# A change to a kernel

A Trainium2 kernel in raw Bass. Each change is traced through the code before it is run; then its result is given, and at the end why.

## The inputs

From the reference program:

~~~python
kernel_name = 'mk_cond_resid_d4_seqx_r8_71c83c'
~~~

The reference program's inputs, by name, type and shape:

~~~text
x: float32 [128, 32, 256]
itok_B_1_198: int32 [128]
itok_Bx257_0_4111: int32 [128, 257]
itok_B_37_3939: int32 [128]
itok_B_0_7: int32 [128]
itok_B_0_6: int32 [128]
L0_cond_weights: float32 [200, 32, 32]
L1_cond_Wq: float32 [256, 256]
L1_cond_Wk: float32 [128, 256]
L1_cond_Wv: float32 [128, 256]
L1_cond_Wo: float32 [256, 256]
L1_cond_q_norm_scale: float32 [32]
L1_cond_k_norm_scale: float32 [32]
L1_cond_k_blocks: float32 [4112, 4, 16, 32]
L1_cond_v_blocks: float32 [4112, 4, 16, 32]
L2_cond_weights: float32 [8, 32, 32]
L3_cond_W: float32 [256, 256]
L3_cond_A: float32 [8, 16, 256]
L3_cond_Bm: float32 [8, 256, 16]
L3_cond_scalings: float32 [8]
~~~

## The kernel

This version passes the check below. Parts that the changes do not touch are left out, as marked.

~~~python
import math
from contextlib import ExitStack
import concourse.bass as bass
from concourse import mybir
def cond_resid_kernel(
    nc, x, cond, table, kvlen, subj, adapt, w0, wq, wk, wv, wo, qscale, kscale, k_blocks, v_blocks, w2, w3, a3, b3, s3, out
):
    f32, bf16, i32 = mybir.dt.float32, mybir.dt.bfloat16, mybir.dt.int32
    ALU = mybir.AluOpType
    ACT = mybir.ActivationFunctionType
    AX = mybir.AxisListType
    B, C, T = x.shape
    NBLK = table.shape[1]
    POOL_BLOCKS, G, BLOCK, HD = k_blocks.shape
    H = wq.shape[0] // HD
    HPG = H // G
    KVD = G * HD
    WINDOW = 128
    W = 11
    WP = 12
    KEYS = W * BLOCK
    GB = 8
    ROWS = GB * W
    NG = B // GB
    TB = 128 // C
    NT = B // TB
    NS = (C + BLOCK - 2) // BLOCK + 1
    NW = NS * B
    HB = BLOCK // 2
    HK = HB * W
    NA, RANK = a3.shape[0], a3.shape[1]
    SCALE = 256.0 ** -0.5
    EPS = 1e-6
    SKIP = 16384.0
    DROP = 1048576.0
    NEG = -1e30
    HALF = HD // 2
# ... lines 38 to 41 left out
    q_d = nc.dram_tensor("q_spill", [NT, 128, T], f32, kind="Internal").ap()
    v_d = nc.dram_tensor("values_by_group", [NG, ROWS * BLOCK, KVD], f32, kind="Internal").ap()
    x1_d = nc.dram_tensor("x1_spill", [NT, 128, T], f32, kind="Internal").ap()
    w0_d = nc.dram_tensor("w0_picked", [B, C * C], f32, kind="Internal").ap()
    w2_d = nc.dram_tensor("w2_picked", [B, C * C], f32, kind="Internal").ap()
    new_d = nc.dram_tensor("written_blocks", [NW * BLOCK, 2 * KVD], f32, kind="Internal").ap()
# ... lines 48 to 50 left out
    with ctx:
        def sb(name, shape, dt=f32):
            return ctx.enter_context(nc.sbuf_tensor(name, shape, dt))
        def sem(name):
            return ctx.enter_context(nc.semaphore(name))
# ... lines 56 to 61 left out
        pex = proom[:, 0:G * KEYS].rearrange("p (g k) -> p g k", g=G)
        troom = sb("pT_room", [128, 2 * 2 * HPG * 128])
        pT = troom[0:HK, :].rearrange("p (g c r) -> p g c r", g=G, c=2)
# ... lines 65 to 87 left out
        ident = sb("ident", [128, 128])
# ... lines 89 to 92 left out
        keypos = sb("keypos", [128, KEYS])
# ... lines 94 to 100 left out
        mask_sel = sb("mask_sel", [128, 2, 128], bf16)
# ... lines 102 to 136 left out
        spread = sb("spread", [128, 3, 128])
# ... lines 138 to 140 left out
        tok_hi = sb("tok_hi", [128, NT])
        tok_lo = sb("tok_lo", [128, NT])
# ... lines 143 to 161 left out
        rms = sb("rms", [128, 2, 3, H])
        qr = [sb(f"qr{i}", [128, T]) for i in range(2)]
        qT = [sb(f"qT{i}", [128, GB, HPG, C]) for i in range(2)]
        pen_hi = sb("pen_hi", [128, KEYS])
        pen = [sb(f"pen{i}", [128, KEYS], bf16) for i in range(2)]
        nmax = sb("nmax", [128, 2, G])
        rsum = sb("rsum", [128, 2, G])
        rrec = sb("rrec", [128, 2, G])
        rrep = sb("rrep", [128, 2, G * HD])
        norm = [sb(f"norm{i}", [128, TB * HPG * C]) for i in range(2)]
        ps_u = [ctx.enter_context(nc.psum_tensor(f"score_banks{i}", [128, 2, 512], f32)) for i in range(2)]
        ps = [ps_u[i // 2][:, i % 2, :] for i in range(4)] + [
            ctx.enter_context(nc.psum_tensor(f"bank{i}", [128, 512], f32)) for i in range(4, 8)]
        ps_o, ps_m = ps[5], [ps[6], ps[7], ps[4]]
        NORM_AT = TB * HPG * C
        s_len, s_tab, s_cond, s_subj, s_adapt = (sem(n) for n in ("len_in", "table_in", "cond_in", "subj_in", "adapt_in"))
        s_gain, s_scal = sem("gain_in"), sem("scal_in")
# ... lines 179 to 199 left out
        s_order = [sem(f"old_reordered{i}") for i in range(2)]
# ... lines 201 to 206 left out
        s_qk, s_max, s_exp, s_rec, s_rrep, s_pt, s_ptc, s_pv = (
            sem(n) for n in ("qk_done", "max_done", "exp_done", "rec_done", "rec_spread", "p_turned", "pT_copied", "pv_done"))
        s_nt, s_ntc = sem("norm_turned"), sem("norm_copied")
        s_oc, s_pen1, s_pen, s_qrd = (sem(n) for n in ("oT_copied", "pen_half", "pen_ready", "q_roped"))
        s_full = [sem(f"misc_full{i}") for i in range(3)]
        s_empty = [sem(f"misc_empty{i}") for i in range(3)]
        block = ctx.enter_context(nc.Block())
        mark = {}
        cmark_iota, cmark_ones, cmark_bd, cmark_masks = 5, 6, 7, 10
        cmark_all = cmark_masks + 4 + HALF
        PREP = {1: [("k0", None)], 2: [("k1", None)], 3: [("k2", None), ("qT", 0)], 5: [("k3", None)], 7: [("qT", 1)]}
        FIRST_PREP = {0: [("qT", 0)], 1: [("qT", 1)], 2: [("k0", None)], 3: [("k1", None)], 4: [("k2", None)],
                      5: [("k3", None)]}
        ROTATE = {0: 0, 4: 1}
        FIN = {1: ("x2", 5), 2: ("x3", 6), 3: ("xa", 7), 0: ("x4", 8)}
        LAST = 4 * (NT - 1) + 9
        BANK = {"x4": 0, "x3": 0, "qT": 0, "x2": 1, "xa": 1, "k0": 2, "k1": 2, "k2": 2, "k3": 2}
        def fin_step(k):
            kind, lag = FIN[k % 4]
            n = (k - lag) // 4
            return [(kind, n)] if 0 <= n < NT else []
        def prep_steps(k):
            grp, table = k // 8 + 1, PREP if k >= 0 else FIRST_PREP
            if not 0 <= grp < NG:
                return []
            return [(kind, grp if u is None else 2 * grp + u) for kind, u in table.get(k % 8, [])]
        def rotated_tiles(k):
            grp = k // 8 + 1
            return [2 * grp + ROTATE[k % 8]] if 1 <= grp < NG and k % 8 in ROTATE else []
        place = {}
        served = [0, 0, 0]
        for k in range(-8, LAST + 1):
            for step in fin_step(k) + prep_steps(k):
                bank = BANK[step[0]]
                place[step] = (bank, served[bank])
                served[bank] += 1
        PER_LOOP = [12, 8, 8]
        LOOPS = B // 16 - 2
        EARLY = 3
        ROPE = 6
        def rope_of_pair(pair):
            return pair + {12: 1}.get(pair, 2) if isinstance(pair, int) and pair >= 12 else pair
        def rope_of_tile(tile):
            return 12 + 2 * tile if isinstance(tile, int) and tile < 2 else NT // 2 + tile
        def misc(step, it):
            bank, before = place[step]
            return bank, before + PER_LOOP[bank] * it
        def await_bank(eng, step, it):
            bank, before = misc(step, it)
            if not isinstance(before, int) or before > 0:
                eng.wait_ge(s_empty[bank], before)
        def await_step(eng, step, it):
            bank, before = misc(step, it)
            eng.wait_ge(s_full[bank], before + 1)
        def await_copied(eng, step, it):
            bank, before = misc(step, it)
            eng.wait_ge(s_empty[bank], before + 1)
        def await_keys(eng, grp, it):
            last = {place[(f"k{i}", grp)][0]: (f"k{i}", grp) for i in range(4)}
            for step in last.values():
                await_copied(eng, step, it)
        def reordered_piece(i, which, piece):
            at = slice(4 * piece, 4 * piece + 4)
            return (new[i][0:ROWS, at, which, :].rearrange("p o (g d) -> p g o d", g=G),
                    old[i][0:ROWS, which, :].rearrange("p (g o d) -> p g o d", g=G, o=BLOCK)[:, :, at, :])
        def pieces_in_slot(k, by_slot):
            if k in (0, 1):
                return 0, (2 * k, 2 * k + 1)
            kk = k + EARLY
            if k < 6 or kk // 8 + 2 >= NG:
                return 0, ()
            return kk // 8 % 2, by_slot.get(k % 8, ())
        def await_refill(eng, k, it):
            kk = max(k, 0) + EARLY
            i, fills = kk // 8 % 2, it + kk // 16 + 1
            eng.wait_ge(s_gold[i], 32 * fills + 32)
            await_keys(eng, kk // 8, it)
            eng.wait_ge(s_vst[i], 16 * fills)
        def run_slots(eng, slot):
            for k in range(-8, 8):
                slot(0, k)
            with eng.Fori(0, LOOPS) as it:
                for k in range(8, 24):
                    slot(it, k)
            for k in range(8 + 16 * LOOPS, LAST + 1):
                slot(0, k)
        @block.vector
        def _(dve):
            v = nc.vector
            done = [0]
            def put(ins):
                done[0] += 1
                ins.then_inc(s_dset, 1)
            def settled():
                dve.wait_ge(s_dset, done[0])
# ... lines 302 to 382 left out
            BIG = 12582912.0
            TWO_PI = 2.0 * math.pi
# ... lines 385 to 387 left out
            PI = 3.1415925
# ... lines 389 to 451 left out
            def tables(which):
                for dst, of, by, lo in ((ctab[:, which, :, 0:HALF], 0, gain, 0), (ctab[:, which, :, HALF:], 0, gain, HALF),
                                        (stab[:, which, :, 0:HALF], 1, ngain, HALF), (stab[:, which, :, HALF:], 1, gain, 0)):
                    put(v.tensor_tensor(dst, trig[:, of, :, :], by[:, which, lo:lo + HALF].unsqueeze(1).broadcast_to([128, NT, HALF]),
                                        ALU.mult))
# ... lines 457 to 469 left out
                def shaped(ap):
                    return ap.rearrange("p (a h d) -> p a h d", a=outer, d=HD)
                def cut(ap, lo, hi):
                    return ap[:, :, :, lo:hi]
                def over_heads(ap, lo, hi):
                    one = ap[:, :, lo:hi].unsqueeze(2) if ap.shape[1] == outer else ap[:, :, lo:hi].unsqueeze(1)
                    return one.broadcast_to([128, outer, inner, hi - lo])
# ... lines 477 to 495 left out
            def scale_by_rstd(dst, dst_sem, index, i):
                outer, inner = dst.shape[1:3]
                dve.wait_ge(s_rope, ROPE * index + ROPE)
                dve.wait_ge(s_rstd, index + 1)
                per_head = rms[:, i, 2, :].rearrange("p (a h) -> p a h", a=outer).unsqueeze(3).broadcast_to([128, outer, inner, HD])
                v.tensor_tensor(dst, rp[:, 3 + i, :].rearrange("p (a h d) -> p a h d", a=outer, d=HD), per_head, ALU.mult).then_inc(dst_sem, 1)
            def look_up_half(it, h):
                at = bass.ds(6 * it + h // 2, 1)
                at_blk = bass.ds(NS + 6 * it + h // 2, 1)
                if h > 0:
                    dve.wait_ge(s_look, 12 * it + h)
                if h % 2 == 0:
                    v.scalar_tensor_tensor(pick[:, :], iota[:, 0:NBLK], slots[:, at_blk], tab[:, :], ALU.is_equal, ALU.mult,
                                           accum_out=blk[:, at_blk]).then_inc(s_look, 1)
                else:
                    v.scalar_tensor_tensor(hjunk[:, :], wrow[:, :], blk[:, at_blk], crow[:, :], ALU.is_equal, ALU.mult,
                                           accum_out=hits[:, at]).then_inc(s_look, 1)
            def parity_of_pair(it, p):
                return rope_of_pair(4 * it + p) % 2 if isinstance(it, int) else p % 2
            def keys_of(p):
                return kv[:, 2 * (p % 4):2 * (p % 4) + 2, 0:KVD].rearrange("p a (h d) -> p a h d", d=HD)
            def rotate_keys(it, p, look=None):
                tile0 = 8 * it + 2 * p
                dve.wait_ge(s_kvc, tile0 + 2)
                rotate(keys_of(p), ctab[:, 1, bass.ds(tile0, 2), :], stab[:, 1, bass.ds(tile0, 2), :], rope_of_pair(4 * it + p),
                       parity_of_pair(it, p), look=look)
            def scale_keys(it, p):
                scale_by_rstd(keys_of(p), s_kr, rope_of_pair(4 * it + p), parity_of_pair(it, p))
            def rotate_queries(it, n, parts):
                at = 4 * it + n
                rotate(qs[n % 2][:, :].rearrange("p (g h d) -> p g h d", g=G, d=HD),
                       ctab[:, 0, bass.ds(at, 1), :], stab[:, 0, bass.ds(at, 1), :], rope_of_tile(at),
                       n % 2 if n >= 2 else rope_of_tile(n) % 2, parts)
            def scale_queries(it, n):
                scale_by_rstd(qr[n % 2][:, :].rearrange("p (h g d) -> p g h d", g=G, d=HD), s_qrd, rope_of_tile(4 * it + n),
                              n % 2 if n >= 2 else rope_of_tile(n) % 2)
# ... lines 532 to 581 left out
            for i in range(2):
                dve.wait_ge(s_gold[i], 32)
                for piece in range(4):
                    v.tensor_copy(*reordered_piece(i, 0, piece)).then_inc(s_order[i], 1)
                if i == 0:
                    scale_keys(3, 3)
            def make_pen(n, n0):
                v.tensor_scalar(pen_hi[:, :], keypos[:, :], tok_hi[:, bass.ds(n, 1)], None, ALU.is_gt).then_inc(s_pen1, 1)
                dve.wait_ge(s_pen1, n + 1)
                v.scalar_tensor_tensor(pen[n0 % 2][:, :], keypos[:, :], tok_lo[:, bass.ds(n, 1)], pen_hi[:, :],
                                       ALU.is_le, ALU.add).then_inc(s_pen, 1)
            def slot(it, k):
                b = 16 * it + k
                if k == -8:
                    make_pen(0, 0)
                if k % 2 == 0 and 0 <= k < B:
                    dve.wait_ge(s_qk, 8 * it + k // 2 + 1)
                    for half in range(2):
                        v.tensor_reduce(nmax[:, k // 2 % 2, 2 * half:2 * half + 2], ps_u[half][:, :, 0:KEYS], AX.X, ALU.max,
                                        negate=True).then_inc(s_max, 1)
                for kind, n in prep_steps(k) if k < 0 else prep_steps(k - 1) if k > 0 else []:
                    bank, _ = misc((kind, n), it)
                    if kind in ("k0", "k1", "k2", "k3"):
                        await_step(dve, (kind, n), it)
                        c, o = int(kind[1]) % 2, 4 * (int(kind[1]) // 2)
                        v.tensor_copy(kT[n % 2][:, :, c, o:o + 4, :].rearrange("p f o w -> p o f w"),
                                      ps_m[bank][:, 0:4 * ROWS].rearrange("p (o f w) -> p o f w", o=4, w=W)).then_inc(s_empty[bank], 1)
                if k % 4 == 0 and 0 <= (k - 4) // 4 < NT:
                    n = (k - 4) // 4
                    dve.wait_ge(s_ntc, 4 * it + n + 1)
                    dve.wait_ge(s_pv, 8 * it + 2 * n + 2)
# ... lines 613 to 615 left out
                for kind, n in fin_step(k):
                    bank, _ = misc((kind, n), it)
                    if kind == "x3":
                        await_step(dve, (kind, n), it)
                        v.tensor_copy(x3T[n % 2][:, :, :].rearrange("p c t -> p (c t)"), ps_m[bank][:, 0:T]).then_inc(s_empty[bank], 1)
                for n in rotated_tiles(k - 2):
                    scale_queries(it, n)
# ... lines 623 to 627 left out
                if k % 2 == 1 and 0 <= k < B:
                    j = k // 2
                    dve.wait_ge(s_exp, b + 1)
                    v.reciprocal(rrec[:, j % 2, :], rsum[:, j % 2, :]).then_inc(s_rec, 1)
                    dve.wait_ge(s_rec, 8 * it + j + 1)
                    if j >= 2:
                        dve.wait_ge(s_nt, 8 * it + j - 1)
                    v.tensor_copy(rrep[:, j % 2, :].rearrange("p (g d) -> p g d", g=G),
                                  rrec[:, j % 2, :].unsqueeze(2).broadcast_to([128, G, HD])).then_inc(s_rrep, 1)
                if 0 <= k < B - 4 and k % 4 == 3:
                    make_pen(4 * it + k // 4 + 1, k // 4 + 1)
                i, pieces = pieces_in_slot(k, {6: (0, 1), 7: (2,), 0: (3,)})
                for piece in pieces:
                    if piece == 0:
                        await_refill(dve, k, it)
                    v.tensor_copy(*reordered_piece(i, 0, piece)).then_inc(s_order[i], 1)
                for kind, n in fin_step(k):
                    bank, _ = misc((kind, n), it)
                    if kind == "x2":
                        dve.wait_ge(s_x1[n % 4], 16 * (it + n // 4) + 16)
                        await_step(dve, (kind, n), it)
                        v.tensor_tensor(x2s[n % 2][:, :], ps_m[bank][:, 0:T], xin[n % 4][:, :], ALU.add).then_inc(s_empty[bank], 1)
                    if kind == "xa":
                        await_step(dve, (kind, n), it)
                        v.tensor_tensor(xam[n % 2][:, :].rearrange("p (f t) -> p f t", f=TB),
                                        ps_m[bank][:, 0:128].rearrange("p (f t) -> p f t", f=TB),
                                        amask[:, bass.ds(16 * it + 4 * n, TB)].unsqueeze(2).broadcast_to([128, TB, C]),
                                        ALU.mult).then_inc(s_empty[bank], 1)
            run_slots(dve, slot)
        @block.gpsimd
        def _(pool):
            made = [0]
            def make(ins):
                made[0] += 1
                ins.then_inc(s_cchain, 1)
            def settled():
                pool.wait_ge(s_cchain, made[0])
# ... lines 665 to 672 left out
            for i, (s_idx, idx, w) in enumerate(((s_cond, cond_i, w0), (s_subj, subj_i, w2))):
                pool.wait_ge(s_idx, 16)
                pool.indirect_dma_start(out=wpick[i][:, :], out_offset=None, in_=w.rearrange("s c d -> s (c d)"),
                                        in_offset=bass.IndirectOffsetOnAxis(ap=idx[:, 0:1], axis=0),
                                        bounds_check=w.shape[0] - 1, oob_is_err=False).then_inc(s_pick[i], 16)
                if i == 0:
                    make(pool.memset(ones[:, :], 1.0))
# ... lines 680 to 703 left out
            for i in range(2):
                for j, src in enumerate((k_old, v_old)):
                    pool.indirect_dma_start(out=old[i][:, j, :], out_offset=None, in_=src,
                                            in_offset=bass.IndirectOffsetOnAxis(ap=base_idx[:, i:i + 1], axis=0),
                                            bounds_check=POOL_BLOCKS - 1, oob_is_err=False).then_inc(s_bg[2 * i + j], 16)
            pool.wait_ge(s_w3, 32)
            for r in range(2):
                at = wnat[:, 12 + 3 * r, :]
                pool.tensor_tensor(out=at, in0=at, in1=ident[:, :], op=ALU.add).then_inc(s_w3i, 1)
            def past_waits():
                pool.sem_inc(s_passed, 1)
            def rstd(index, i):
                pool.wait_ge(s_ms, index + 1)
                pool.tensor_tensor(out=rms[:, i, 2, :], in0=rms[:, i, 1, :], in1=halfpow[:, :], op=ALU.pow).then_inc(s_rstd, 1)
# ... lines 718 to 736 left out
            def stage_index(i, j, g2):
                past_waits()
                pool.tensor_copy(g_idx[0:ROWS, 2 * i + j:2 * i + j + 1], rd_idx[0:ROWS, j, bass.ds(g2, 1)]).then_inc(s_gix[j], 1)
            def gather_old(i, g2):
                stage_index(i, 0, g2)
                pool.wait_ge(s_gix[0], g2 + 1)
                past_waits()
                for j, src in enumerate((k_old, v_old)):
                    pool.indirect_dma_start(out=old[i][0:ROWS, j, :], out_offset=None, in_=src,
                                            in_offset=bass.IndirectOffsetOnAxis(ap=g_idx[0:ROWS, 2 * i:2 * i + 1], axis=0),
                                            bounds_check=POOL_BLOCKS - 1, oob_is_err=False).then_inc(s_gold[i], 16)
            def gather_new(i, g2, reordered):
                stage_index(i, 1, g2)
                pool.wait_ge(s_gix[1], g2 + 1)
                pool.wait_ge(s_order[i], reordered)
                past_waits()
                pool.indirect_dma_start(out=new[i][0:ROWS, :, :, :].rearrange("p o k c -> p (o k c)"), out_offset=None, in_=new_blocks,
                                        in_offset=bass.IndirectOffsetOnAxis(ap=g_idx[0:ROWS, 2 * i + 1:2 * i + 2], axis=0),
                                        bounds_check=NW - 1, oob_is_err=False).then_inc(s_gnew[i], 16)
# ... lines 756 to 776 left out
            def slot(it, k):
                b = 16 * it + k
                for n in rotated_tiles(k):
                    rstd(rope_of_tile(4 * it + n), n % 2)
                kk = k + EARLY
                i, j, grp = (kk // 8) % 2, kk % 8, kk // 8 + 2
                if j == 3 and k >= 0 and grp + 1 < NG:
                    gather_old(1 - i, 2 * it + grp + 1)
                if j == 4 and k > 0 and grp < NG:
                    fills = it + kk // 16 + 1
                    pool.wait_ge(s_gnew[i], 16 * fills)
                    gather_new(i, 2 * it + grp, 8 * fills + 8)
# ... lines 789 to 809 left out
            def past_waits():
                sp.sem_inc(s_sp_passed, 1)
            def load_and_spill(n, u, load):
                if load:
                    sp.wait_ge(s_l0, n + 1)
                    sp.dma_start(xin[u][:, :], x_t[n + 4, :, :]).then_inc(s_xin[u], 16)
                sp.wait_ge(s_x1c, n + 1)
                sp.dma_start(x1_d[n, :, :], x1s[u][:, :]).then_inc(s_spill[u], 16)
                sp.wait_ge(s_qc, n + 1)
                past_waits()
                sp.dma_start(q_d[n, :, :], q1s[u][:, :]).then_inc(s_spill[u], 16)
# ... lines 821 to 844 left out
            def slot(it, k):
                grp = k // 8 + 1
                for n in rotated_tiles(k - 2):
                    if n + 2 < NT:
                        sp.wait_ge(s_rope, ROPE * rope_of_tile(4 * it + n) + ROPE)
                        past_waits()
                        sp.dma_start(qs[n % 2][:, :], q_d[4 * it + n + 2, :, :]).then_inc(s_q[n % 2], 16)
                if grp < NG:
                    i, fills = grp % 2, it + grp // 2
                    if k % 8 == 0:
                        sp.wait_ge(s_gnew[i], 16 * fills + 16)
                        past_waits()
                        sp.dma_start(v_d[2 * it + grp, :, :].rearrange("(r o) c -> r o c", o=BLOCK), new[i][0:ROWS, :, 1, :]).then_inc(s_vst[i], 16)
                    if k % 8 == 3:
                        sp.wait_ge(s_vst[i], 16 * fills + 16)
                        if grp >= 2:
                            past_waits()
                            sp.wait_ge(s_pv, 8 * it + GB // 2 * (grp - 1))
                        past_waits()
                        by_key = v_d[2 * it + grp, :, :].rearrange("(f w o c) d -> o w f (c d)", f=GB, w=W, c=2)
                        for o in range(HB):
                            sp.dma_start(vg[i][W * o:W * o + W, :, :, :].rearrange("p f c d -> p f (c d)"), by_key[o]).then_inc(s_vin[i], 16)
                for kind, n in fin_step(k):
                    if kind == "x2" and n + 4 < NT:
                        await_copied(sp, (kind, n), it)
                        sp.dma_start(xin[n % 4][:, :], x1_d[4 * it + n + 4, :, :]).then_inc(s_x1[n % 4], 16)
                    if kind == "x4":
                        await_copied(sp, (kind, n), it)
                        sp.dma_start(out_t[4 * it + n, :, :], x4s[n % 2][:, :]).then_inc(s_out[n % 2], 16)
# ... lines 874 to 877 left out
        def _(act):
# ... lines 879 to 902 left out
            def copy_weights(i, dst, src):
                act.wait_ge(s_wt, i + 1)
                a.activation(dst[:, :, :].rearrange("p c o -> p (c o)"), src[:, :], ACT.Copy).then_inc(s_wtc, 1)
            for i, dst in enumerate((wkvT, wqT, woT)):
                copy_weights(i, dst, ps[i])
# ... lines 908 to 913 left out
            act.wait_ge(s_trig, 3)
            a.activation(trig[:, 0, :, :], trig[:, 0, :, :], ACT.Copy, scale=-2.0, bias=1.0).then_inc(s_trig, 1)
            def permute_base(i, j):
                act.wait_ge(s_bg[2 * i + j], 16)
                a.activation(new[i][:, :, j, :].rearrange("p o (g d) -> p g o d", g=G),
                             old[i][:, j, :].rearrange("p (g o d) -> p g o d", g=G, o=BLOCK), ACT.Copy).then_inc(s_perm, 1)
                if j == 1:
                    act.wait_ge(s_perm, 2 * i + 2)
                    act.dma_start(new_rows[(0, NS - 1)[i]], new[i][:, :, :, :].rearrange("p o k c -> p (o k c)")).then_inc(s_bs[i], 16)
            def copy_x1T(n, u):
                act.wait_ge(s_l0, n + 1)
                if not isinstance(n, int) or n >= 2:
                    act.wait_ge(s_kvp, n - 1)
                a.activation(xT[u % 2][:, :, :].rearrange("p c t -> p (c t)"), ps[u % 2][:, 0:T], ACT.Copy).then_inc(s_xtc, 1)
            def copy_kv_x1(n, u, turn):
                if turn is not None:
                    act.wait_ge(s_scat[u], 16 * turn)
                act.wait_ge(s_kvp, n + 1)
                a.activation(kv[:, u, :], ps[4 + u % 2][:, 0:2 * KVD], ACT.Copy).then_inc(s_kvc, 1)
                if turn is not None or u >= 4:
                    act.wait_ge(s_spill[u % 4], 32 * (2 * (0 if turn is None else turn) + u // 4))
                a.activation(x1s[u % 4][:, :], ps[2 + u % 2][:, 0:T], ACT.Copy).then_inc(s_x1c, 1)
                a.activation(q1s[u % 4][:, :], ps[4 + u % 2][:, 2 * KVD:2 * KVD + T], ACT.Copy).then_inc(s_qc, 1)
            def eight(n0, turn, last):
                for u in range(8):
                    if not (last and u == 7):
                        copy_x1T(n0 + u + 1, u + 1)
                    copy_kv_x1(n0 + u, u, turn)
                    if turn is None and u in BASE_AFTER:
                        permute_base(*BASE_AFTER[u])
                    if turn is None and u == 6:
                        copy_weights(3, w3T, ps[6])
                        copy_weights(4, abT, ps[7])
            BASE_AFTER = {0: (0, 1), 1: (1, 0), 2: (1, 1)}
# ... lines 948 to 954 left out
            for i in range(2):
                act.wait_ge(s_gold[i], 32)
                for piece in range(4):
                    a.activation(*reordered_piece(i, 1, piece), ACT.Copy).then_inc(s_order[i], 1)
            def slot(it, k):
                b = 16 * it + k
                if k % 4 == 0 and 0 <= (k - 4) // 4 < NT:
                    n = (k - 4) // 4
                    act.wait_ge(s_nt, 8 * it + 2 * n + 2)
                    if n >= 2:
                        act.wait_ge(s_oc, 4 * it + n - 1)
                    a.activation(norm[n % 2][:, :], ps_o[:, NORM_AT:2 * NORM_AT], ACT.Copy).then_inc(s_ntc, 1)
                if k % 2 == 0 and 0 <= k < B:
                    if k >= 4:
                        act.wait_ge(s_rec, 8 * it + k // 2 - 1)
                    for half in range(2):
                        act.wait_ge(s_max, b + half + 1)
                        for i in range(2):
                            g = 2 * half + i
                            last = a.activation(pex[:, g, :], ps_u[half][:, i, 0:KEYS], ACT.Exp,
                                                bias=nmax[:, k // 2 % 2, g:g + 1], accum_out=rsum[:, k // 2 % 2, g:g + 1])
                        last.then_inc(s_exp, 1)
                if k % 2 == 1 and 0 <= k < B:
                    if k >= 3:
                        act.wait_ge(s_pv, 8 * it + k // 2)
                    for half in range(2):
                        act.wait_ge(s_pt, b + half)
                        a.activation(pT[:, 2 * half:2 * half + 2, :, :].rearrange("p g c r -> p g (c r)"), ps_u[half][0:HK, :, 0:2 * 128],
                                     ACT.Copy).then_inc(s_ptc, 1)
                for kind, n in fin_step(k - 1):
                    bank, _ = misc((kind, n), it)
                    if kind == "x4":
                        if k >= 9:
                            act.wait_ge(s_out[n % 2], 16 * (2 * it + n // 2) + 16)
                        await_step(act, (kind, n), it)
                        a.activation(x4s[n % 2][:, :], ps_m[bank][:, 0:T], ACT.Copy).then_inc(s_empty[bank], 1)
                i, pieces = pieces_in_slot(k, {7: (0, 1), 1: (2, 3)})
                for piece in pieces:
                    if piece == 0:
                        await_refill(act, k, it)
                    a.activation(*reordered_piece(i, 1, piece), ACT.Copy).then_inc(s_order[i], 1)
                for kind, n in prep_steps(k):
                    bank, _ = misc((kind, n), it)
                    m = ps_m[bank]
                    if kind == "qT":
                        await_step(act, (kind, n), it)
                        a.activation(qT[n // 2 % 2][:, TB * (n % 2):TB * (n % 2) + TB, :, :],
                                     m[:, 0:HPG * 128].rearrange("p (h f t) -> p f h t", h=HPG, f=TB),
                                     ACT.Copy, scale=SCALE).then_inc(s_empty[bank], 1)
            run_slots(act, slot)
        @block.tensor
        def _(pe):
# ... lines 1007 to 1020 left out
            def row_in_every_partition(s_done):
                mm(ps[6][:, 0:NW], ones[:, :], diag[:, :, :].rearrange("p s b -> p (s b)"), start=True, stop=True).then_inc(s_done, 1)
            def relay(rows, bank):
                for at, i in enumerate(rows):
                    last = mm(bank[:, NT * at:NT * at + NT], spread[:, i, :], of_tile[:, :], start=True, stop=True)
                return last
# ... lines 1027 to 1048 left out
            def first_stage(n, u, turn):
                pe.wait_ge(s_xin[u % 4], 16 * (2 * turn + u // 4) + 16)
                if not isinstance(n, int) or n >= 2:
                    pe.wait_ge(s_xtc, n - 1)
                for c in range(2):
                    last = mm(ps[u % 2][:, 128 * c:128 * c + 128], xin[u % 4][:, 128 * c:128 * c + 128],
                              bd[:, bass.ds(n, 1), :].rearrange("p a b -> p (a b)"), start=True, stop=True)
                last.then_inc(s_l0, 1)
            def project(n, u):
# ... lines 1058 to 1069 left out
                last.then_inc(s_kvp, 1)
            def eight(n0, turn, last):
                for u in range(8):
                    if not (last and u == 7):
                        first_stage(n0 + u + 1, (u + 1) % 8, turn + (u + 1) // 8)
                    project(n0 + u, u)
                    if isinstance(n0, int) and n0 == 0 and u == RELAY_AFTER:
                        pe.wait_ge(s_dset, mark["spread"])
                        relay((0,), ps[6]).then_inc(s_relay, 1)
                    if isinstance(n0, int) and n0 == 0 and u == 5:
# ... lines 1080 to 1084 left out
            RELAY_AFTER = 1
# ... lines 1086 to 1091 left out
            for j in range(2):
                mm(ps[7][0:ROWS, NG * j:NG * j + NG], gspread[:, j, :, :].rearrange("p f w -> p (f w)"), of_group[:, :],
                   start=True, stop=True)
            mm(ps[7][:, 128:128 + B], ones[:, :], adiag[:, :], start=True, stop=True).then_inc(s_reads, 1)
            eight(NT - 8, NT // 8 - 1, True)
            pe.wait_ge(s_xtc, NT)
            pe.wait_ge(s_kvc, NT)
            pe.wait_ge(s_x1c, NT)
            pe.wait_ge(s_qc, NT)
            pe.wait_ge(s_dset, mark["amask"])
            pe.wait_ge(s_cchain, cmark_all)
            def misc_step(it, kind, n):
                bank, _ = misc((kind, n), it)
                m = ps_m[bank]
                if kind == "qT":
                    pe.wait_ge(s_qrd, 4 * it + n + 1)
                    await_bank(pe, (kind, n), it)
                    for h in range(HPG):
                        last = turn_over(m[:, 128 * h:128 * h + 128],
                                         qr[n % 2][:, 128 * h:128 * h + 128], ident[:, :])
                if kind[0] == "k":
                    i, odd, o0 = n % 2, int(kind[1]) % 2, 4 * (int(kind[1]) // 2)
                    if kind == "k0":
                        pe.wait_ge(s_gnew[i], 16 * (it + n // 2) + 16)
                    await_bank(pe, (kind, n), it)
                    for o in range(4):
                        last = turn_over(m[:, ROWS * o:ROWS * o + ROWS], new[i][0:ROWS, 2 * (o0 + o) + odd, 0, :], ident[0:ROWS, 0:ROWS])
                if kind == "x2":
                    pe.wait_ge(s_oc, 4 * it + n + 1)
                    await_bank(pe, (kind, n), it)
                    for h in range(HPG):
                        last = mm(m[:, 0:T], oT[n % 2][:, h, :, :].rearrange("p f t -> p (f t)"), woT[:, h, :],
                                  start=(h == 0), stop=(h == HPG - 1))
                if kind == "x3":
                    if n == 0:
                        pe.wait_ge(s_bd[1], 16 * TB)
                    await_copied(pe, ("x2", n), it)
                    await_bank(pe, (kind, n), it)
                    for c in range(2):
                        last = mm(m[:, 128 * c:128 * c + 128], x2s[n % 2][:, 128 * c:128 * c + 128],
                                  bd[:, bass.ds(4 * it + n, 1), :].rearrange("p a b -> p (a b)"), start=True, stop=True)
                if kind == "xa":
                    await_copied(pe, ("x3", n), it)
                    await_bank(pe, (kind, n), it)
                    for c in range(2):
                        last = mm(m[:, 0:128], abT[:, 0, 128 * c:128 * c + 128], x3T[n % 2][:, c, :], start=(c == 0), stop=(c == 1))
                if kind == "x4":
                    await_copied(pe, ("xa", n), it)
                    await_bank(pe, (kind, n), it)
                    for c in range(2):
                        mm(m[:, 0:T], x3T[n % 2][:, c, :], w3T[:, c, :], start=(c == 0), stop=False)
                    last = mm(m[:, 0:T], xam[n % 2][:, :], abT[:, 1, :], start=False, stop=True)
                last.then_inc(s_full[bank], 1)
            def slot(it, k):
                b = 16 * it + k
                if k % 2 == 0 and 0 <= k < B:
                    grp, f, n = k // 8, k % 8, k // 4
                    if k % 4 == 0:
                        await_copied(pe, ("qT", n), it)
                        pe.wait_ge(s_pen, 4 * it + n + 1)
                    if f == 0:
                        await_keys(pe, grp, it)
                    if k >= 2:
                        pe.wait_ge(s_ptc, b)
                    for g in range(G):
                        mm(ps_u[g // 2][:, g % 2, 0:KEYS], mask_sel[:, k // 2 % 2, :], pen[n % 2][:, :], start=True, stop=False)
                    for f2 in range(2):
                        for g in range(G):
                            rows = slice(HD * g, HD * g + HD)
                            last = mm(ps_u[g // 2][HPG * C * f2:HPG * C * f2 + HPG * C, g % 2, 0:KEYS],
                                      qT[grp % 2][rows, f + f2, :, :].rearrange("p h t -> p (h t)"),
                                      kT[grp % 2][rows, f + f2, :, :, :].rearrange("p c o w -> p (c o w)"), start=False, stop=True)
                    last.then_inc(s_qk, 1)
                if k % 2 == 0 and 0 <= k - 2 < B:
                    kb = k - 2
                    pe.wait_ge(s_ptc, b)
                    if kb % GB == 0:
                        pe.wait_ge(s_vin[kb // GB % 2], 16 * HB * (it + kb // 16) + 16 * HB)
                    if kb % 4 == 0 and kb >= 4:
                        pe.wait_ge(s_oc, 4 * it + kb // 4)
                    if kb % 4 == 2:
                        pe.wait_ge(s_ntc, 4 * it + kb // 4 + 1)
                    for f2 in range(2):
                        f = kb % GB + f2
                        col = HPG * C * (f % TB)
                        for c in range(2):
                            for g in range(G):
                                last = mm(ps_o[HD * g:HD * g + HD, col:col + HPG * C], vg[kb // GB % 2][:, f, c, HD * g:HD * g + HD],
                                          pT[:, g, c, HPG * C * f2:HPG * C * f2 + HPG * C], start=(c == 0), stop=(c == 1))
                    last.then_inc(s_pv, 1)
                if k % 2 == 1 and 0 <= k - 1 < B:
                    for half in range(2):
                        pe.wait_ge(s_exp, b + half)
                        for i in range(2):
                            for c in range(2):
                                last = turn_over(ps_u[half][0:HK, i, 128 * c:128 * c + 128],
                                                 pex[:, 2 * half + i, HK * c:HK * c + HK], ident[:, :])
                        last.then_inc(s_pt, 1)
                for kind, n in fin_step(k):
                    misc_step(it, kind, n)
                for kind, n in prep_steps(k):
                    misc_step(it, kind, n)
                if k % 2 == 1 and 0 <= k - 1 < B:
                    j = k // 2
                    pe.wait_ge(s_rrep, 8 * it + j + 1)
                    at = NORM_AT + 128 * (j % 2)
                    turn_over(ps_o[:, at:at + 128], rrep[:, j % 2, :], ident[:, :]).then_inc(s_nt, 1)
            run_slots(pe, slot)
_INS = ["x", "itok_B_1_198", "itok_Bx257_0_4111", "itok_B_37_3939", "itok_B_0_7", "itok_B_0_6", "L0_cond_weights", "L1_cond_Wq",
        "L1_cond_Wk", "L1_cond_Wv", "L1_cond_Wo", "L1_cond_q_norm_scale", "L1_cond_k_norm_scale", "L1_cond_k_blocks",
        "L1_cond_v_blocks", "L2_cond_weights", "L3_cond_W", "L3_cond_A", "L3_cond_Bm", "L3_cond_scalings"]
_OUTS = [((128, 32, 256), "float32")]
def kernel(**inputs):
# ... lines 1205 to 1210 left out
    for name in _INS:
        a = _np.ascontiguousarray(inputs[name])
        arrays[f"in_{name}_dram"] = a
        args.append(nc.dram_tensor(f"in_{name}_dram", a.shape, _mybir.dt.from_np(a.dtype), kind="ExternalInput").ap())
    for i, (shape, dtype) in enumerate(_OUTS):
        dt = _mybir.dt.from_np(_np.dtype(dtype))
        args.append(nc.dram_tensor(f"out_{i}_dram", shape, dt, kind="ExternalOutput").ap())
# ... lines 1218 to 1221 left out
~~~

## The check

Each version is built for the chip and then run in the instruction-level simulator with its race detector on. The run must end, and the outputs must be finite and agree with the reference within bounds. A version can fail by a data race, a semaphore race, a deadlock, NaN or inf, wrong values, a read of memory that it has not written, or a refusal by the build. The simulator fills memory that was never written with NaN and refuses most reads of bytes that still belong to an earlier tile.

## Change 1, to the kernel above

~~~diff
--- before.py
+++ after.py
@@ -162,8 +162,8 @@
         rms = sb("rms", [128, 2, 3, H])
         qr = [sb(f"qr{i}", [128, T]) for i in range(2)]
         qT = [sb(f"qT{i}", [128, GB, HPG, C]) for i in range(2)]
-        pen_hi = sb("pen_hi", [128, KEYS])
-        pen = [sb(f"pen{i}", [128, KEYS], bf16) for i in range(2)]
+        pen_hi = spread[:, :, :].rearrange("p s b -> p (s b)")[:, 0:2 * KEYS].rearrange("p (i k) -> p i k", i=2)
+        pens = sb("pens", [128, NT, KEYS], bf16)
         nmax = sb("nmax", [128, 2, G])
         rsum = sb("rsum", [128, 2, G])
         rrec = sb("rrec", [128, 2, G])
@@ -172,7 +172,7 @@
         ps_u = [ctx.enter_context(nc.psum_tensor(f"score_banks{i}", [128, 2, 512], f32)) for i in range(2)]
         ps = [ps_u[i // 2][:, i % 2, :] for i in range(4)] + [
             ctx.enter_context(nc.psum_tensor(f"bank{i}", [128, 512], f32)) for i in range(4, 8)]
-        ps_o, ps_m = ps[5], [ps[6], ps[7], ps[4]]
+        ps_t, ps_o, ps_m = ps[4], ps[5], [ps[6], ps[7]]
         NORM_AT = TB * HPG * C
         s_len, s_tab, s_cond, s_subj, s_adapt = (sem(n) for n in ("len_in", "table_in", "cond_in", "subj_in", "adapt_in"))
         s_gain, s_scal = sem("gain_in"), sem("scal_in")
@@ -208,8 +208,8 @@
             sem(n) for n in ("qk_done", "max_done", "exp_done", "rec_done", "rec_spread", "p_turned", "pT_copied", "pv_done"))
         s_nt, s_ntc = sem("norm_turned"), sem("norm_copied")
         s_oc, s_pen1, s_pen, s_qrd = (sem(n) for n in ("oT_copied", "pen_half", "pen_ready", "q_roped"))
-        s_full = [sem(f"misc_full{i}") for i in range(3)]
-        s_empty = [sem(f"misc_empty{i}") for i in range(3)]
+        s_full = [sem(f"misc_full{i}") for i in range(2)]
+        s_empty = [sem(f"misc_empty{i}") for i in range(2)]
         block = ctx.enter_context(nc.Block())
         mark = {}
         cmark_iota, cmark_ones, cmark_bd, cmark_masks = 5, 6, 7, 10
@@ -220,7 +220,7 @@
         ROTATE = {0: 0, 4: 1}
         FIN = {1: ("x2", 5), 2: ("x3", 6), 3: ("xa", 7), 0: ("x4", 8)}
         LAST = 4 * (NT - 1) + 9
-        BANK = {"x4": 0, "x3": 0, "qT": 0, "x2": 1, "xa": 1, "k0": 2, "k1": 2, "k2": 2, "k3": 2}
+        BANK = {"x4": 0, "x3": 1, "x2": 1, "xa": 1, "k0": 0, "k1": 0, "k2": 0, "k3": 0}
         def fin_step(k):
             kind, lag = FIN[k % 4]
             n = (k - lag) // 4
@@ -233,14 +233,16 @@
         def rotated_tiles(k):
             grp = k // 8 + 1
             return [2 * grp + ROTATE[k % 8]] if 1 <= grp < NG and k % 8 in ROTATE else []
+        def in_slot(k):
+            return fin_step(k) + prep_steps(k)
         place = {}
-        served = [0, 0, 0]
+        served = [0, 0]
         for k in range(-8, LAST + 1):
-            for step in fin_step(k) + prep_steps(k):
-                bank = BANK[step[0]]
+            for step in in_slot(k):
+                bank = BANK[step[0]] if step[0] in BANK else 1 - step[1] % 2
                 place[step] = (bank, served[bank])
                 served[bank] += 1
-        PER_LOOP = [12, 8, 8]
+        PER_LOOP = [14, 14]
         LOOPS = B // 16 - 2
         EARLY = 3
         ROPE = 6
@@ -585,27 +587,21 @@
                     v.tensor_copy(*reordered_piece(i, 0, piece)).then_inc(s_order[i], 1)
                 if i == 0:
                     scale_keys(3, 3)
-            def make_pen(n, n0):
-                v.tensor_scalar(pen_hi[:, :], keypos[:, :], tok_hi[:, bass.ds(n, 1)], None, ALU.is_gt).then_inc(s_pen1, 1)
-                dve.wait_ge(s_pen1, n + 1)
-                v.scalar_tensor_tensor(pen[n0 % 2][:, :], keypos[:, :], tok_lo[:, bass.ds(n, 1)], pen_hi[:, :],
-                                       ALU.is_le, ALU.add).then_inc(s_pen, 1)
-            def slot(it, k):
-                b = 16 * it + k
-                if k == -8:
-                    make_pen(0, 0)
-                if k % 2 == 0 and 0 <= k < B:
-                    dve.wait_ge(s_qk, 8 * it + k // 2 + 1)
-                    for half in range(2):
-                        v.tensor_reduce(nmax[:, k // 2 % 2, 2 * half:2 * half + 2], ps_u[half][:, :, 0:KEYS], AX.X, ALU.max,
-                                        negate=True).then_inc(s_max, 1)
-                for kind, n in prep_steps(k) if k < 0 else prep_steps(k - 1) if k > 0 else []:
+            def copy_keys(it, k):
+                for kind, n in prep_steps(k):
                     bank, _ = misc((kind, n), it)
                     if kind in ("k0", "k1", "k2", "k3"):
                         await_step(dve, (kind, n), it)
                         c, o = int(kind[1]) % 2, 4 * (int(kind[1]) // 2)
                         v.tensor_copy(kT[n % 2][:, :, c, o:o + 4, :].rearrange("p f o w -> p o f w"),
                                       ps_m[bank][:, 0:4 * ROWS].rearrange("p (o f w) -> p o f w", o=4, w=W)).then_inc(s_empty[bank], 1)
+            def slot(it, k):
+                b = 16 * it + k
+                if k % 2 == 0 and 0 <= k < B:
+                    dve.wait_ge(s_qk, 8 * it + k // 2 + 1)
+                    for half in range(2):
+                        v.tensor_reduce(nmax[:, k // 2 % 2, 2 * half:2 * half + 2], ps_u[half][:, :, 0:KEYS], AX.X, ALU.max,
+                                        negate=True).then_inc(s_max, 1)
                 if k % 4 == 0 and 0 <= (k - 4) // 4 < NT:
                     n = (k - 4) // 4
                     dve.wait_ge(s_ntc, 4 * it + n + 1)
@@ -634,8 +630,8 @@
                         dve.wait_ge(s_nt, 8 * it + j - 1)
                     v.tensor_copy(rrep[:, j % 2, :].rearrange("p (g d) -> p g d", g=G),
                                   rrec[:, j % 2, :].unsqueeze(2).broadcast_to([128, G, HD])).then_inc(s_rrep, 1)
-                if 0 <= k < B - 4 and k % 4 == 3:
-                    make_pen(4 * it + k // 4 + 1, k // 4 + 1)
+                if k % 8 != 5:
+                    copy_keys(it, k)
                 i, pieces = pieces_in_slot(k, {6: (0, 1), 7: (2,), 0: (3,)})
                 for piece in pieces:
                     if piece == 0:
@@ -653,6 +649,20 @@
                                         ps_m[bank][:, 0:128].rearrange("p (f t) -> p f t", f=TB),
                                         amask[:, bass.ds(16 * it + 4 * n, TB)].unsqueeze(2).broadcast_to([128, TB, C]),
                                         ALU.mult).then_inc(s_empty[bank], 1)
+                if k % 8 == 5:
+                    copy_keys(it, k)
+            def make_pens(m):
+                if not isinstance(m, int):
+                    dve.wait_ge(s_pen, 2 * m)
+                for i in range(2):
+                    v.tensor_scalar(pen_hi[:, i, :], keypos[:, :], tok_hi[:, bass.ds(2 * m + i, 1)], None, ALU.is_gt).then_inc(s_pen1, 1)
+                for i in range(2):
+                    dve.wait_ge(s_pen1, 2 * m + i + 1)
+                    v.scalar_tensor_tensor(pens[:, bass.ds(2 * m + i, 1), :].rearrange("p a k -> p (a k)"), keypos[:, :],
+                                           tok_lo[:, bass.ds(2 * m + i, 1)], pen_hi[:, i, :], ALU.is_le, ALU.add).then_inc(s_pen, 1)
+            make_pens(0)
+            with dve.Fori(1, NT // 2) as m:
+                make_pens(m)
             run_slots(dve, slot)
         @block.gpsimd
         def _(pool):
@@ -956,6 +966,7 @@
                 act.wait_ge(s_gold[i], 32)
                 for piece in range(4):
                     a.activation(*reordered_piece(i, 1, piece), ACT.Copy).then_inc(s_order[i], 1)
+            V_PIECES = {6: (0,), 7: (1, 2), 0: (3,)}
             def slot(it, k):
                 b = 16 * it + k
                 if k % 4 == 0 and 0 <= (k - 4) // 4 < NT:
@@ -974,13 +985,22 @@
                             last = a.activation(pex[:, g, :], ps_u[half][:, i, 0:KEYS], ACT.Exp,
                                                 bias=nmax[:, k // 2 % 2, g:g + 1], accum_out=rsum[:, k // 2 % 2, g:g + 1])
                         last.then_inc(s_exp, 1)
+                if k % 2 == 0:
+                    i, pieces = pieces_in_slot(k, V_PIECES)
+                    for piece in pieces:
+                        if piece == 0:
+                            await_refill(act, k, it)
+                        a.activation(*reordered_piece(i, 1, piece), ACT.Copy).then_inc(s_order[i], 1)
                 if k % 2 == 1 and 0 <= k < B:
                     if k >= 3:
                         act.wait_ge(s_pv, 8 * it + k // 2)
+                    i, pieces = pieces_in_slot(k, V_PIECES)
                     for half in range(2):
                         act.wait_ge(s_pt, b + half)
-                        a.activation(pT[:, 2 * half:2 * half + 2, :, :].rearrange("p g c r -> p g (c r)"), ps_u[half][0:HK, :, 0:2 * 128],
+                        a.activation(pT[:, 2 * half:2 * half + 2, :, :].rearrange("p g c r -> p (g c r)"), ps_t[0:HK, :],
                                      ACT.Copy).then_inc(s_ptc, 1)
+                        if half < len(pieces):
+                            a.activation(*reordered_piece(i, 1, pieces[half]), ACT.Copy).then_inc(s_order[i], 1)
                 for kind, n in fin_step(k - 1):
                     bank, _ = misc((kind, n), it)
                     if kind == "x4":
@@ -988,11 +1008,6 @@
                             act.wait_ge(s_out[n % 2], 16 * (2 * it + n // 2) + 16)
                         await_step(act, (kind, n), it)
                         a.activation(x4s[n % 2][:, :], ps_m[bank][:, 0:T], ACT.Copy).then_inc(s_empty[bank], 1)
-                i, pieces = pieces_in_slot(k, {7: (0, 1), 1: (2, 3)})
-                for piece in pieces:
-                    if piece == 0:
-                        await_refill(act, k, it)
-                    a.activation(*reordered_piece(i, 1, piece), ACT.Copy).then_inc(s_order[i], 1)
                 for kind, n in prep_steps(k):
                     bank, _ = misc((kind, n), it)
                     m = ps_m[bank]
@@ -1100,6 +1115,7 @@
             pe.wait_ge(s_qc, NT)
             pe.wait_ge(s_dset, mark["amask"])
             pe.wait_ge(s_cchain, cmark_all)
+            pe.wait_ge(s_pen, NT)
             def misc_step(it, kind, n):
                 bank, _ = misc((kind, n), it)
                 m = ps_m[bank]
@@ -1142,19 +1158,31 @@
                         mm(m[:, 0:T], x3T[n % 2][:, c, :], w3T[:, c, :], start=(c == 0), stop=False)
                     last = mm(m[:, 0:T], xam[n % 2][:, :], abT[:, 1, :], start=False, stop=True)
                 last.then_inc(s_full[bank], 1)
+            def turn_half(it, k, half):
+                b = 16 * it + k
+                pe.wait_ge(s_exp, b + half)
+                if k > 1 or half == 1:
+                    pe.wait_ge(s_ptc, b - 1 + half)
+                for i in range(2):
+                    for c in range(2):
+                        at = 128 * (2 * i + c)
+                        last = turn_over(ps_t[0:HK, at:at + 128], pex[:, 2 * half + i, HK * c:HK * c + HK], ident[:, :])
+                last.then_inc(s_pt, 1)
+            def behind(k):
+                first = k % 8 in (3, 7) and k > 0
+                return [step for step in prep_steps(k) if not (first and step[0] == {3: "k2", 7: "qT"}[k % 8])]
             def slot(it, k):
                 b = 16 * it + k
                 if k % 2 == 0 and 0 <= k < B:
                     grp, f, n = k // 8, k % 8, k // 4
                     if k % 4 == 0:
                         await_copied(pe, ("qT", n), it)
-                        pe.wait_ge(s_pen, 4 * it + n + 1)
                     if f == 0:
                         await_keys(pe, grp, it)
-                    if k >= 2:
-                        pe.wait_ge(s_ptc, b)
                     for g in range(G):
-                        mm(ps_u[g // 2][:, g % 2, 0:KEYS], mask_sel[:, k // 2 % 2, :], pen[n % 2][:, :], start=True, stop=False)
+                        if k >= 2 and g % 2 == 0:
+                            pe.wait_ge(s_exp, b - 1 + g // 2)
+                        mm(ps_u[g // 2][:, g % 2, 0:KEYS], mask_sel[:, k // 2 % 2, :], pens[:, bass.ds(4 * it + n, 1), :].rearrange("p a k -> p (a k)"), start=True, stop=False)
                     for f2 in range(2):
                         for g in range(G):
                             rows = slice(HD * g, HD * g + HD)
@@ -1180,16 +1208,13 @@
                                           pT[:, g, c, HPG * C * f2:HPG * C * f2 + HPG * C], start=(c == 0), stop=(c == 1))
                     last.then_inc(s_pv, 1)
                 if k % 2 == 1 and 0 <= k - 1 < B:
-                    for half in range(2):
-                        pe.wait_ge(s_exp, b + half)
-                        for i in range(2):
-                            for c in range(2):
-                                last = turn_over(ps_u[half][0:HK, i, 128 * c:128 * c + 128],
-                                                 pex[:, 2 * half + i, HK * c:HK * c + HK], ident[:, :])
-                        last.then_inc(s_pt, 1)
-                for kind, n in fin_step(k):
-                    misc_step(it, kind, n)
-                for kind, n in prep_steps(k):
+                    turn_half(it, k, 0)
+                for kind, n in in_slot(k):
+                    if (kind, n) not in behind(k):
+                        misc_step(it, kind, n)
+                if k % 2 == 1 and 0 <= k - 1 < B:
+                    turn_half(it, k, 1)
+                for kind, n in behind(k):
                     misc_step(it, kind, n)
                 if k % 2 == 1 and 0 <= k - 1 < B:
                     j = k // 2
~~~

### Trace

1. Hunks in order.
 - `pen_hi` becomes a view of `spread`; `pens` [128, NT, KEYS] bf16 replaces two `pen` buffers.
 - `ps_t` = bank 4; misc banks shrink to ps[6] and ps[7]; `s_full`/`s_empty` become two each.
 - `BANK`, `in_slot`, `place` and `PER_LOOP = [14, 14]` change.
 - DVE: `make_pen` goes, `copy_keys` moves to slot k, and `make_pens` runs in a loop before the slots.
 - ACT: V pieces move to k%8 = 6, 7, 0; the pT copy reads `ps_t`.
 - PE: waits `s_pen` NT; `turn_half` and `behind` are new; the score matmuls wait on `s_exp` instead of `s_ptc`.

2. Constants. The output is (128, 32, 256), so B=128, C=32, TB=4, NT=32, NG=16, LOOPS=6. Four pieces of 4 give BLOCK=16; KEYS=176, HB=8, HK=88, ROWS=88, G=4, HPG=2, HD=32.

3. Shapes. `spread` is f32 with 3*128 = 384 columns; 2*176 = 352 fit and split into [128, 2, 176]. `pens` costs 32*176*2 = 11264 bytes; 704 + 704 bytes leave, so growth is 9856 bytes per partition. The other allocations are partly left out, so no total can be formed. `ps_t[0:HK, :]` is 512 f32, one full bank; `pT[:, 2h:2h+2]` is 2*2*128 = 512, in the same order (g, c, r) as `at = 128 * (2 * i + c)`. DVE and ACT operands are legal, and PSUM is written only by PE in f32.

4. Is `spread` still read when `make_pens(0)` overwrites it? Its reader is `relay` on PE. `make_pens` reads `tok_hi` and `tok_lo`, but the lines that fill them are left out. `make_pens` also stands behind `dve.wait_ge(s_gold[i], 32)`, late in the prologue. The printed lines show no later relay.

5. Pen counts. m=0: `s_pen1` reaches 2, waits 1 and 2; `s_pen` reaches 2. m=1: waits `s_pen` 2 before rewriting `pen_hi`, then `s_pen1` 3 and 4. m=15 (last, as Fori's end is exclusive: slots resume at 8+16*LOOPS): `s_pen` ends at 32 = NT. PE's `pe.wait_ge(s_pen, NT)` covers every tile. Could it deadlock? DVE before it needs gathers and `scale_keys(3, 3)`, nothing from a PE slot in the printed lines. Tile 4*it+n is the tile formerly in `pen[n % 2]`.

6. Misc counts per 16 slots. Bank 0: x4 4, keys 8, odd qT 2 = 14. Bank 1: x2, x3, xa 12, even qT 2 = 14. Do references from before slot 8 also shift by 14? k3 of group 1 (slot 5) to group 3 (slot 21): x4 at 8, 12, 16, 20, odd qT at 7, 15, and eight keys: 14. qT 2 (slot 3) to qT 6 (slot 19): x2 at 5, 9, 13, 17, x3 at 6, 10, 14, 18, xa at 7, 11, 15, 19, qT 4, and qT 6: 14. qT 3 (slot 7) to qT 7 (slot 23): four x4, eight keys, two qT: 14. xa 0 (7) to xa 4 (23): 14. `4 * it` keeps the parity that picks the qT bank.

7. Does PE issue misc steps in `place` order? Slot 3: xa, k2, then half 1, then qT. Slot 7: xa, qT, then half 1. Slot 1 or 9: x2, then k0 behind. Slot 5: x2, then k3 behind. Per bank the order is that of `in_slot`. Negative slots have `first` False and keep order.

8. First use of the two banks. qT 0 now takes ps[7] at slot -8 with no bank wait. Its last prologue contents are the `gspread` rows and the amask columns. PE waits `s_dset` for `mark["amask"]`, and `s_pen` 32 comes after all DVE prologue instructions in that in-order queue. The group indices must be read before the gathers behind `s_gold`. k0 takes ps[6] after qT 1, waiting empty 1. Bank 4 at slot 1 is free through `pe.wait_ge(s_kvc, NT)` and `pe.wait_ge(s_qc, NT)`.

9. `turn_half`. k=1: half 0 waits exp 1, half 1 waits exp 2 and ptc 1. k=3: half 0 waits exp 3, ptc 2; half 1 exp 4, ptc 3. k=127: ptc 126 and 127. ACT waits pt k and k+1. Thus PE never writes bank 4 while ACT reads it, which the Trainium skill's PSUM page calls a collision.

10. Scores without `s_ptc`. k=2: g=0 waits exp 1, g=2 waits exp 2; each half's exp followed `s_max`, so the DVE reduction is over too. `nmax` slot j%2 is rewritten after `s_qk`, which follows exp of pair j-1. `pex` is rewritten by ACT after its own pT copies, which waited on both `s_pt` values. pT is still guarded by `s_pv` on one side and `pe.wait_ge(s_ptc, b)` before the value matmuls on the other.

11. Cycles, steady slots.
 - Slot 9: PE half 0, x2 (needs `s_oc` from DVE slot 8), half 1 (needs ACT's first copy), then k0, which needs x4 copied; ACT copies x4 after both pT halves, already supplied. DVE's k0 copy precedes its x2 add; k0 does not wait for x2.
 - Slot 10: x3 needs x2 from DVE 9; k1 needs k0 from DVE 9.
 - Slot 11: xa and k2 need DVE 10; qT needs xa from DVE 11, whose inputs precede it on PE.
 - Slot 12: x4 needs k2 and xa, both DVE 11. Slot 13: x2 needs qT copied by ACT 11; k3 needs x4 from ACT 13; DVE takes x2 first, as PE issues it.
 - Slot 15: odd qT needs k3 from DVE 13 and `s_qrd` from DVE 14. None closes a cycle.

12. V pieces. k=0 gives (0, 1), k=1 (2, 3), k=6 (0), k=7 (1, 2), k=8 (3): four each, so `s_order` still gains 8 per group. k=14: `await_refill` waits gold[0] 96 (gather at Pool slot 8), k3 of group 2 (DVE 13), vst[0] 32 (SP 8). All are upstream. The new gather at k%8 = 1 follows slot 0's piece.

13. Key buffer reuse. k0 of group n is turned in slot 8(n-1)+1, after the last score matmul of group n-2 on PE, where matmuls complete in program order. DVE's earlier copy waits on that step. Shared `s_empty` increments by ACT and DVE are serialized by `await_bank`.

14. No fault appears in the printed lines. The riskiest new access is PE's second-half turn into `ps_t`, closed by `pe.wait_ge(s_ptc, b - 1 + half)`. Remaining doubts are the unprinted SBUF total (+9856 bytes) and, in left-out lines, what orders `make_pens` after the last use of `spread`. The forecast is a pass.

Verdict before the run: it passes the check (chance of passing: 82 in 100).

### Result

The version passed the check.

## Why change 1 passed

A near version failed with a data race:

~~~text
RaceCondition: Single-core race (core 0)
WRITE(spread) without proper synchronization with prior op READ(spread) which is DVE instruction #329, but this WRITE is only synchronized with DVE instructions through #328.
[cut]
~~~

From that version to this one:

~~~diff
--- before.py
+++ after.py
@@ -163,5 +163,5 @@
         qr = [sb(f"qr{i}", [128, T]) for i in range(2)]
         qT = [sb(f"qT{i}", [128, GB, HPG, C]) for i in range(2)]
-        pen_hi = spread[:, 0:2, :].rearrange("p s b -> p (s b)")[:, 0:KEYS]
+        pen_hi = spread[:, :, :].rearrange("p s b -> p (s b)")[:, 0:2 * KEYS].rearrange("p (i k) -> p i k", i=2)
         pens = sb("pens", [128, NT, KEYS], bf16)
         nmax = sb("nmax", [128, 2, G])
@@ -652,9 +652,16 @@
                 if k % 8 == 5:
                     copy_keys(it, k)
-            with dve.Fori(0, NT) as n:
-                v.tensor_scalar(pen_hi, keypos[:, :], tok_hi[:, bass.ds(n, 1)], None, ALU.is_gt).then_inc(s_pen1, 1)
-                dve.wait_ge(s_pen1, n + 1)
-                v.scalar_tensor_tensor(pens[:, bass.ds(n, 1), :].rearrange("p a k -> p (a k)"), keypos[:, :], tok_lo[:, bass.ds(n, 1)], pen_hi,
-                                       ALU.is_le, ALU.add).then_inc(s_pen, 1)
+            def make_pens(m):
+                if not isinstance(m, int):
+                    dve.wait_ge(s_pen, 2 * m)
+                for i in range(2):
+                    v.tensor_scalar(pen_hi[:, i, :], keypos[:, :], tok_hi[:, bass.ds(2 * m + i, 1)], None, ALU.is_gt).then_inc(s_pen1, 1)
+                for i in range(2):
+                    dve.wait_ge(s_pen1, 2 * m + i + 1)
+                    v.scalar_tensor_tensor(pens[:, bass.ds(2 * m + i, 1), :].rearrange("p a k -> p (a k)"), keypos[:, :],
+                                           tok_lo[:, bass.ds(2 * m + i, 1)], pen_hi[:, i, :], ALU.is_le, ALU.add).then_inc(s_pen, 1)
+            make_pens(0)
+            with dve.Fori(1, NT // 2) as m:
+                make_pens(m)
             run_slots(dve, slot)
         @block.gpsimd
~~~

The easiest place to break is the reuse of `pen_hi`, now a view of `spread`. The near version had one `pen_hi` in `dve.Fori(0, NT)`. `dve.wait_ge(s_pen1, n + 1)` orders each `scalar_tensor_tensor` after the `tensor_scalar` that feeds it. Nothing made the next trip's `tensor_scalar`, a write, wait for the previous `scalar_tensor_tensor`, a read. The message names READ(spread) #329 with synchronization only through #328; likely these are that read and the awaited write.

This version adds `dve.wait_ge(s_pen, 2 * m)` before both halves are rewritten. At m=1 the wait is 2 and both reads of m=0 have incremented `s_pen`; at m=15 it is 30, from 15 earlier calls of two. Each half has its own 176 columns, and `make_pens(0)` has no earlier pen reader to wait for.

The rule comes from the message: the checker does not take DVE issue order as ordering between a read and a later write. The Trainium skill's VectorE page denies only same-engine read-after-write safety without a semaphore, so it does not state this write-after-read case. In the opening kernel `make_pen` was protected across slots: PE waited for `s_pen` before the scores, and DVE waited for `s_qk` before the next `make_pen`.

The trace in hindsight. The forecast was right. Step 5 decided it: it noted that m=1 "waits `s_pen` 2 before rewriting `pen_hi`", the wait that the near version lacked. Step 14 nevertheless ranked the `ps_t` turn as riskiest.

Step 7 is false in "Slot 3: xa": the lag is 7, so `fin_step(3)` gives n=-1 and no step; the first xa is in slot 7. It is false in the same way for slot 1: x2 has lag 5, so `fin_step(1)` is empty and the first x2 is in slot 5. The bank order it concluded still holds.

Steps 4, 8 and 14 rested on left-out prologue lines: what orders the `relay` reads of `spread`, the last contents of the misc banks and the SBUF total. The pass settles these for the build and simulator, not for the chip.

To carry over. When per-iteration scratch is moved into a tight loop on one engine, look for a wait on the semaphore of its last reader before the next trip's write, as well as the wait that orders that reader after the write.
